# A change to a kernel

A Trainium2 kernel in raw Bass. Each change is traced through the code before it is run; then its result is given, and at the end why.

## The inputs

The reference program's inputs, by name, type and shape:

~~~text
x: float32 [8, 1024, 512]
condB_zX: float32 [8]
condB_zY: float32 [8]
condB_zR: float32 [8]
itok_B_0_2: int32 [8]
itok_B_0_7: int32 [8]
itok_B_0_6: int32 [8]
L1_cond_W1: float32 [512, 128]
L1_cond_b1: float32 [128]
L1_cond_v: float32 [128]
L2_cond_weight: float32 [8, 512, 512]
L2_cond_bias: float32 [8, 512]
L3_cond_down_w: float32 [8, 512, 128]
L3_cond_down_b: float32 [8, 128]
L3_cond_up_w: float32 [8, 128, 512]
L3_cond_up_b: float32 [8, 512]
L3_cond_ln_g: float32 [8, 512]
L3_cond_ln_b: float32 [8, 512]
~~~

## The kernel

This version passes the check below. Parts that the changes do not touch are left out, as marked.

~~~python
from contextlib import ExitStack
import numpy as np
import concourse.bass as bass
from concourse import mybir
F32 = mybir.dt.float32
F32R = mybir.dt.float32r
I32 = mybir.dt.int32
ALU = mybir.AluOpType
ACT = mybir.ActivationFunctionType
AX = mybir.AxisListType
P = 128
BIG = -1.0e30
EPS = 1e-5
TABLE = 4
Z_X, Z_Y, CENTRE, MINUS_R = range(TABLE)
def wait_past(eng, sem, count):
    if isinstance(count, int) and count <= 0:
        return
    eng.wait_ge(sem, count)
class Chain:
    def __init__(self, sem, per_batch):
        self.sem, self.per_batch, self.n = sem, per_batch, 0
# ... lines 23 to 30 left out
def build(nc, x, condB_zX, condB_zY, condB_zR, itok_B_0_2, itok_B_0_7, itok_B_0_6,
          L1_W1, L1_b1, L1_v, L2_w, L2_b, L3_dw, L3_db, L3_uw, L3_ub, L3_g, L3_b, out):
    B, S, D = x.shape
    A = L1_W1.shape[1]
    NJ = S // P
    KD = D // P
    NC = NJ // 2
# ... lines 38 to 42 left out
    YB, XB, OB = 3, 2, 4
    EDGE = 32
    with ExitStack() as ctx:
# ... lines 46 to 49 left out
        def sem(name):
            return ctx.enter_context(nc.semaphore(name))
        ident = sb("ident", [P, P])
# ... lines 53 to 57 left out
        raw3 = sb("raw3", [P, 3, B])
        iota_i = sb("iota_i", [P, NJ], I32)
        table = sb("table", [P, TABLE, B])
        xn = sb("xn", [P, NC, 2, D + 2])
        xu = sb("xu", [P, NC, 2, D])
        xd = sb("xd", [P, 2, 2, D])
# ... lines 64 to 80 left out
        wn_wd = sb("wn_wd", [P, KD + 1, D])
        wn = wn_wd[:, 0:KD, :]
        wd = wn_wd[:, KD, :].rearrange("p (k a) -> p k a", a=P)
        w_diagonal = wn_wd[:, :, :].rearrange("p k h -> p (k h)").rearrange("p (k h) -> p k h", h=D + P)[:, :, 0:P]
        wth = sb("wth", [P, KD, D], F32R)
        wtl = sb("wtl", [P, KD, D], F32R)
        vh = sb("vh", [P, KD, P], F32R)
        vl = sb("vl", [P, KD, P], F32R)
        wu = sb("wu", [P, D])
        wuh = sb("wuh", [P, 2, D], F32R)
        wul = sb("wul", [P, 2, D], F32R)
# ... lines 92 to 94 left out
        g_row = sb("g_row", [P, 2, D])
        start_row = sb("start_row", [P, 2, D])
        rest_row = sb("rest_row", [P, 2, D])
        up_row = sb("up_row", [P, D])
        zf = x2f[:, 0, :]
        zh = sb("zh", [P, S], F32R)
        zl = sb("zl", [P, S], F32R)
        x3 = sb("x3", [P, XB, D])
        o_sb = sb("o_sb", [P, OB, D])
# ... lines 104 to 108 left out
        ends = zh[0:2 * EDGE, :].rearrange("p (j m) -> p j m", m=P)
        edge_parts = zl[0:2 * EDGE, 0:D]
# ... lines 111 to 117 left out
        ys = [ps(f"y{i}", D) for i in range(YB)]
        NF = 5
        front_ps = ctx.enter_context(nc.psum_tensor("front_ps", [P, NF, 512], F32))
        pair_a = front_ps[:, 0:2, :].rearrange("p b n -> p (b n)")
        pair_b = front_ps[:, 2:4, :].rearrange("p b n -> p (b n)")
        cbank = front_ps[:, 4, :]
        hidden_ps = (cbank, pair_a[:, 0:512])
        scalars = pair_a[:, 0:3 * B]
# ... lines 126 to 131 stand in the diff
        GROUP_BANK = ((0, 1, 2), (3, 4, 2))
        GROUP_ORDER = (2, 0, 1)
        NG = len(GROUPS)
        off = [0]
        def cols(n):
            off[0] += n
            return small[:, off[0] - n:off[0]]
# ... lines 139 to 153 left out
        rows_taken = sem("rows_taken")
        const_made = sem("const_made")
        table_made = sem("table_made")
# ... lines 157 to 183 left out
        x1t_ready = sem("x1t_ready")
# ... lines 185 to 203 left out
        x2h_ready = sem("x2h_ready")
        x2l_ready = sem("x2l_ready")
        wn_ready = sem("wn_ready")
        v_ps = sem("v_ps")
        vh_ready = sem("vh_ready")
        vl_ready = sem("vl_ready")
        bz_ps = sem("bz_ps")
        bz_ready = sem("bz_ready")
        wt_ps = sem("wt_ps")
        wth_ready = sem("wth_ready")
        wtl_ready = sem("wtl_ready")
        wuh_ready = sem("wuh_ready")
        wul_ready = sem("wul_ready")
        g_loaded = [sem(f"g_loaded{q}") for q in range(2)]
        z_ps = sem("z_ps")
        zf_ready = sem("zf_ready")
        zl_ready = sem("zl_ready")
        y_ps = sem("y_ps")
        y_seeded = sem("y_seeded")
        x3_ready = sem("x3_ready")
# ... lines 224 to 233 left out
        dve_setup = sem("dve_setup")
        pool_own = sem("pool_own")
        x_loaded = [sem(f"x_loaded{c}") for c in range(NC)]
        above_loaded = [sem(f"above_loaded{c}") for c in range(NC)]
        below_added = [sem(f"below_added{c}") for c in range(NC)]
        base_stored = [sem(f"base_stored{i}") for i in range(XB)]
        stored = [sem(f"stored{i}") for i in range(OB)]
        LAST, FIRST_LAST = B - 1, 2
        CONST_DMAS, SCALAR_DMAS, EDGE_DMAS, CONST_MADE = 3, 3, 4, 3
        ABOVE_DMAS = [4] + [1] * (NC - 1)
        BELOW_DMAS = [1] * (NC - 1) + [4]
        def bank(b, t):
            return ys[(NJ * b + t) % YB]
        def half(h):
            return slice(h * HALF, (h + 1) * HALF)
        def blk(j):
            return slice(j * P, (j + 1) * P)
        def run(opening, first, steady, last):
            opening()
            first()
            for b in range(B - 2):
                steady(b, b + 1, b + 2, 1 - b % 2)
            steady(B - 2, B - 1, None, 1)
# ... lines 257 to 261 left out
        def _(sp):
            def col(a):
                return a.rearrange("(p o) -> p o", o=1)
            def load_first(c):
                r0 = c * 2 * P
                sp.dma_start(xn[:, c, :, 1:D + 1], x[0:1, r0:r0 + 2 * P, :].rearrange(
                    "b (j p) d -> p (b j) d", p=P)).then_inc(x_loaded[c], 16)
            def load_constants():
                sp.dma_start(w1[:, :, :], L1_W1.rearrange("(k p) a -> p k a", p=P)).then_inc(const_in, 16)
                sp.dma_start(b1_col[:, :], col(L1_b1)).then_inc(const_in, 16)
                sp.dma_start(v_col[:, :], col(L1_v)).then_inc(const_in, 16)
            def load_above(n, c):
                r0, size = c * 2 * P, 2 * P
                if n > 1:
                    sp.wait_ge(l0_done, NC * (n - 1) + c + 1)
                def get(dst, lo, hi):
# ... lines 278 to 282 left out
                    sp.dma_start(dst, src).then_inc(above_loaded[c], 16)
# ... lines 284 to 290 left out
            def load_own(n, c):
                r0 = c * 2 * P
                sp.wait_ge(l0_done, NC * (n - 1) + c + 1)
                sp.dma_start(xn[:, c, :, 1:D + 1], x[bass.ds(n, 1), r0:r0 + 2 * P, :].rearrange(
                    "b (j p) d -> p (b j) d", p=P)).then_inc(x_loaded[c], 16)
            def token(tok, n, count):
                return sp.value_load(tok.rearrange("(o b) -> o b", o=1)[:, bass.ds(n, 1)],
                                     min_val=0, max_val=count - 1)
# ... lines 299 to 304 stand in the diff
                    sp.dma_start(dst, a[bass.ds(token_value, 1), :].to_broadcast([P, D])).then_inc(row_loaded, 16)
                wait_past(sp, start_ready, n)
                wait_past(sp, rest_ready, n)
                fetch(up_row[:, :], L3_ub, profile)
                wait_past(sp, y_seeded, NJ * (n - 1))
                fetch(start_row[:, n % 2, :], L2_b, subject)
                wait_past(sp, x3_ready, NJ * (n - 1))
                fetch(rest_row[:, n % 2, :], L3_b, profile)
                wait_past(sp, wul_ready, n)
                sp.dma_start(wu[:, :], L3_uw[bass.ds(profile, 1), :, :].rearrange("s p h -> p (s h)")
# ... lines 315 to 321 stand in the diff
                sp.dma_start(wd, L3_dw[bass.ds(profile, 1), :, :].rearrange(
                    "s (k p) h -> p (s k) h", p=P)).then_inc(wt_loaded, 16)
                sp.dma_start(b_col[:, :], L2_b[bass.ds(subject, 1), :].rearrange(
                    "s (k p) -> p (s k)", p=P), allow_slow_non_contiguous=True).then_inc(wt_loaded, 16)
                wait_past(sp, bz_ready, n)
                sp.dma_start(bd_col[:, :], L3_db[bass.ds(profile, 1), :].rearrange("s p -> p s")
                             ).then_inc(wt_loaded, 16)
            def load_scale(n):
                profile = tokens[n][1]
                wait_past(sp, y_free, NJ * (n - 1))
                sp.dma_start(g_row[:, n % 2, :], L3_g[bass.ds(profile, 1), :].to_broadcast([P, D])
                             ).then_inc(g_loaded[n % 2], 16)
            def load_mask(n):
                kind = tokens[n][2]
                sp.wait_ge(const_made, 2)
                wait_past(sp, al_ready, n)
                sp.dma_start(mask[:, :], masks[:, bass.ds(kind, 1), :].rearrange("p o m -> p (o m)")
                             ).then_inc(mask_loaded, 16)
            def load_next(m, c):
                if m + 1 < B:
                    load_above(m + 1, c)
                    load_own(m + 1, c)
            def opening():
# ... lines 345 to 351 left out
                load_tokens(0)
# ... lines 353 to 362 left out
                load_tokens(1)
            def first():
                load_rows(1)
                load_scale(1)
                load_next(1, 0)
                load_mask(1)
                load_linear(1)
# ... lines 370 to 376 stand in the diff
                    load_scale(m)
                    load_next(m, 0)
                    load_mask(m)
                    load_linear(m)
# ... lines 381 to 388 stand in the diff
        @block.gpsimd
        def _(pool):
            own = [0]
            def link(ins):
                own[0] += 1
                ins.then_inc(pool_own, 1)
                pool.wait_ge(pool_own, own[0])
            def diagonals():
                link(pool.memset(strip, 0.0))
# ... lines 398 to 400 left out
                for part in range(2):
                    for side in range(2):
                        column = ends_f[:, :, side * (P - 1)]
                        ins = pool.affine_select(
                            out=column, in_=column, compare_op=ALU.not_equal, fill=1.0,
                            base=-EDGE * part - side * NJ, pattern=[[-1, NJ]], channel_multiplier=1)
                        if part + side < 2:
                            link(ins)
                ins.then_inc(ends_made, 1)
                pool.wait_ge(ends_made, 1)
                link(pool.memset(ident[:, :], 0.0))
                pool.affine_select(out=ident[:, :], in_=ident[:, :], compare_op=ALU.not_equal, fill=1.0,
                                   base=0, pattern=[[-1, P]], channel_multiplier=1).then_inc(const_made, 1)
            def constants():
                link(pool.memset(masks[:, :, :], 0.0))
                for kind, (op, sign) in enumerate(((ALU.is_ge, 1), (ALU.is_ge, -1), (ALU.not_equal, 1))):
                    own_block = masks[:, kind, 0:P]
                    link(pool.affine_select(out=own_block, in_=own_block, compare_op=op, fill=BIG,
                                            base=0, pattern=[[-sign, P]], channel_multiplier=sign))
                for kind, (op, sign) in enumerate(((ALU.is_gt, 1), (ALU.is_gt, -1), (ALU.not_equal, 1))):
                    pairs = masks[:, kind, P:P + NB].rearrange("p (a b) -> p a b", b=NJ)
                    link(pool.affine_select(out=pairs, in_=pairs, compare_op=op, fill=BIG, base=0,
                                            pattern=[[sign, NJ], [-sign, NJ]], channel_multiplier=0))
                count = [masks[:, kind, P + NB:MASK] for kind in range(3)]
                link(pool.iota(iota_i[:, :], pattern=[[P, NJ]], base=1, channel_multiplier=1))
                link(pool.tensor_copy(count[0], iota_i[:, :]))
                link(pool.tensor_scalar(count[1], count[0], -1.0, float(S + 1), ALU.mult, ALU.add))
                pool.memset(count[2], float(S - 1)).then_inc(const_made, 1)
                pool.memset(minus_half[:, :], -0.5).then_inc(const_made, 1)
            def add_below(m, c):
# ... lines 431 to 439 left out
                if c == NC - 1:
# ... lines 441 to 446 left out
            def left_and_right(m, c):
                pool.wait_ge(halo, NC * m + c + 1)
                wait_past(pool, l0_done, NC * m + c - 1)
                pool.tensor_tensor(xd[:, c % 2, :, :], xn[:, c, :, 0:D], xn[:, c, :, 2:D + 2],
# ... lines 451 to 455 left out
            def rest_difference(n):
                pool.wait_ge(row_loaded, 48 * n + 48)
                row = rest_row[:, n % 2, :]
                pool.tensor_tensor(row, row, up_row[:, :], ALU.subtract).then_inc(rest_ready, 1)
# ... lines 460 to 464 left out
            def finish(b, t):
                pool.wait_ge(scaled, NJ * b + t + 1)
                pool.wait_ge(base_stored[t % XB], 16 * (NJ // XB * b + t // XB) + 32)
                pool.dma_start(out[bass.ds(b, 1), blk(t), :].rearrange("b p d -> p (b d)"),
                               o_sb[:, t % OB, :], accum_op=ALU.add).then_inc(stored[t % OB], 16)
            def rest_up(n, q):
                pool.wait_ge(wuh_ready, n + 1)
                pool.tensor_tensor(wul[:, q, :], wu[:, :], wuh[:, q, :].bitcast(F32),
                                   ALU.subtract).then_inc(wul_ready, 1)
            def rest_x2(n, q, k):
                pool.wait_ge(x2h_ready, KD * n + k + 1)
                pool.wait_ge(x2s, NG * (KD * n + k + 1))
                pool.tensor_tensor(x2l[q][:, k, :], x2f[:, k % 2, :], x2h[q][:, k, :].bitcast(F32),
                                   ALU.subtract).then_inc(x2l_ready, 1)
# ... lines 479 to 553 left out
        def _(pe):
            mm = pe.matmul
            def split_product(dst, parts, first, last):
                for q, (lhs, rhs) in enumerate(parts):
                    ins = mm(dst, lhs, rhs, start=first and q == 0, stop=last and q == len(parts) - 1,
                             skip_group_check=True)
                return ins
            def transpose_x1(n, q, c):
# ... lines 562 to 568 stand in the diff
                    for j in range(2):
                        ins = pe.transpose(pair[:, k * 2 * P + j * P:k * 2 * P + (j + 1) * P],
                                           x1[q][:, k, 2 * c + j, :], ident[:, :])
                ins.then_inc(xt_ps, 1)
            def fill(bank):
                pe.wait_ge(edges_clear, 1)
                mm(bank, filler[:, 0:P], filler, start=True, stop=True).then_inc(rows_filled, 1)
            def keep_warm():
                pe.wait_ge(edges_clear, 1)
                mm(pair_b[:, 0:512], filler[:, 0:P], filler, start=True, stop=True)
            def spread_scalars():
                pe.wait_ge(scalars_in, 16 * SCALAR_DMAS)
# ... lines 581 to 591 stand in the diff
                mm(row_ps[t], ends[:, t, :], edge_parts, start=False, stop=True, skip_group_check=True
                   ).then_inc(rows_summed, 1)
            def score_hidden(n, q, h):
                pe.wait_ge(x1t_ready, NC * n + 2 * h + 2)
                if n == 0:
                    pe.wait_ge(const_in, 16 * CONST_DMAS)
# ... lines 598 to 604 stand in the diff
                ins.then_inc(h_ps, 1)
            def spread_scores(n, h):
                pe.wait_ge(th_ready, 2 * n + h + 1)
                pe.wait_ge(x1t_ready, NC * n + 3)
                mm(pair_b[:, half(h)], v_col[:, 0:1].to_broadcast([P, P]), th[:, half(h)], start=True, stop=True
                   ).then_inc(sc_ps, 1)
            def scores_by_row(n):
                pe.wait_ge(th_ready, 2 * n + 2)
                for j in range(NJ):
                    ins = mm(SN[:, j:j + 1], th[:, blk(j)], v_col[:, :], start=True, stop=True)
                ins.then_inc(sn_ps, 1)
            def down_through_w(n):
                pe.wait_ge(wn_ready, n + 1)
                pe.wait_ge(th_ready, 2 * n + 2)
                for hb in range(KD):
                    for ob in range(KD):
                        ins = mm(pair_a[:, blk(hb)], wn[:, ob, blk(hb)], wd[:, ob, :],
                                 start=ob == 0, stop=ob == KD - 1)
                ins.then_inc(v_ps, 1)
                for ob in range(KD):
                    ins = mm(BZ, wd[:, ob, :], b_col[:, ob:ob + 1], start=ob == 0, stop=ob == KD - 1)
                ins.then_inc(bz_ps, 1)
            def block_sums(n):
# ... lines 628 to 630 left out
                mm(ZG, ones[:, :], E_ROW, start=True, stop=True).then_inc(g_ps, 1)
            def transpose_w(n, part):
                if part == 0:
                    pe.wait_ge(x2s, KD * NG * (n + 1))
                for hb in W_PARTS[part]:
                    if hb == 3:
                        pe.wait_ge(zf_ready, 4 * n + 4)
                    for ob in range(KD):
# ... lines 639 to 644 stand in the diff
                pe.wait_ge(vl_ready, n + 1)
                pe.wait_ge(bz_ready, n + 1)
                for j in range(4 * h, 4 * h + 4):
                    ins = pe.transpose(pair_a[:, blk(j)], pn[:, blk(j)], ident[:, :])
                ins.then_inc(pt_ps, 1)
            def transpose_alpha(n):
                pe.wait_ge(al_ready, n + 1)
                pe.wait_ge(sb_read, 2 * n + 2)
                for j in range(NJ):
                    ins = pe.transpose(pair_b[:, blk(j)], AL[:, j:j + 1].to_broadcast([P, P]), ident[:, :])
                ins.then_inc(al_ps, 1)
            def pool_blocks(n, q, k, groups):
                for g in groups:
# ... lines 658 to 667 left out
                    for j in range(j0, j1):
                        o = (j - j0) * (P + 1)
                        ins = mm(front_ps[:, GROUP_BANK[k % 2][g], o:o + P + 1], x1[q][:, k, j, :],
# ... lines 671 to 679 left out
                            pe.wait_ge(x2l_ready, KD * n + k + 1)
                        ins = split_product(pair_a[:, half(h)], (
                            (vh[:, k, :], x2h[q][:, k, half(h)]), (vl[:, k, :], x2h[q][:, k, half(h)]),
                            (vh[:, k, :], x2l[q][:, k, half(h)])), k == 0, k == KD - 1)
                    if k == KD - 1:
                        ins.then_inc(z_ps, 1)
            def linear(b, q, t):
# ... lines 687 to 694 stand in the diff
                ins.then_inc(y_ps, 1)
            def adapter_up(b, q, t):
                y = bank(b, t)
                pe.wait_ge(x3_ready, NJ * b + t + 1)
                if t == 0:
                    pe.wait_ge(wul_ready, b + 1)
                if t % (NJ // 2) == 0:
                    pe.wait_ge(zl_ready, 2 * b + t // (NJ // 2) + 1)
                ins = split_product(y[:, :], (
                    (zh[:, blk(t)], wuh[:, q, :]), (zh[:, blk(t)], wul[:, q, :]),
                    (zl[:, blk(t)], wuh[:, q, :])), False, True)
                ins.then_inc(u_ps, 1)
            def opening():
                keep_warm()
                fill(ys[0][:, :])
                spread_scalars()
                keep_warm()
# ... lines 712 to 727 stand in the diff
                score_hidden(0, 0, 1)
# ... lines 729 to 736 stand in the diff
                transpose_alpha(0)
                pool_blocks(0, 0, 0, (1,))
                pool_blocks(0, 0, 0, (0,))
                pool_blocks(0, 0, 0, (2,))
                pool_blocks(0, 0, 1, (0, 1))
                pool_blocks(0, 0, 1, (2,))
                pool_blocks(0, 0, 2, (0, 1))
                pool_blocks(0, 0, 2, (2,))
# ... lines 745 to 753 stand in the diff
                linear(0, 0, 1)
                adapter_up(0, 0, 0)
                transpose_x1(1, 1, 2)
                transpose_x1(1, 1, 3)
                score_hidden(1, 1, 0)
                score_hidden(1, 1, 1)
                spread_scores(1, 0)
# ... lines 761 to 831 left out
        def _(act):
            def copy(dst, src):
                return act.activation(dst, src, ACT.Identity)
            def reflect(m, c):
                act.wait_ge(x_loaded[c], 16 * m + 16)
                copy(xn[:, c, :, 0:D + 2:D + 1], xn[:, c, :, 2:D:D - 3]).then_inc(halo, 1)
# ... lines 838 to 850 left out
            def scale_edges():
                act.wait_ge(table_made, 1)
                act.wait_ge(edges_in, 16 * EDGE_DMAS)
                zy = table[0:EDGE, Z_Y, 0:1]
                act.activation(edges_y, edges, ACT.Identity, scale=zy).then_inc(edges_scaled, 1)
                act.activation(edge_parts[0:EDGE, :], edges, ACT.Identity, scale=zy).then_inc(edges_split, 1)
            def square(c):
                act.wait_ge(x_loaded[c], 16)
# ... lines 859 to 864 stand in the diff
                for j in range(2):
                    act.activation(row_ps[2 * c + j], xd[:, c % 2, j, :], ACT.Identity,
                                   scale=scalar(Z_X, 0)).then_inc(rows_seeded, 1)
            def centre(m, c):
                act.wait_ge(around, NC * (m - 1) + c + 1)
                act.activation(xd[:, c % 2, :, :], xn[:, c, :, 1:D + 1], ACT.Identity,
                               bias=scalar(CENTRE, m), scale=scalar(MINUS_R, m)
                               ).then_inc(c_done, 1)
            def keep_x1t(n, q, c):
                act.wait_ge(xt_ps, NC * n + c + 1)
                wait_past(act, y_ps, NJ * (n - 2) + 2 * c + 2)
                pair = (pair_b, pair_a)[c % 2]
                copy(x1t[q][:, :, c * 2 * P:(c + 1) * 2 * P],
                     pair[:, :].rearrange("p (k q) -> p k q", k=KD)).then_inc(x1t_ready, 1)
# ... lines 879 to 887 left out
            def row_exps(n):
                act.wait_ge(negm_ready, n + 1)
                for j in range(NJ):
                    ins = act.activation(pn[:, blk(j)], pn[:, blk(j)], ACT.Exp, bias=NEGM[:, j:j + 1],
                                         accum_out=ZD[:, j:j + 1])
                ins.then_inc(p_exp, 1)
            def round_v(n):
                act.wait_ge(v_ps, n + 1)
                wait_past(act, z_ps, 2 * n)
                copy(vh[:, :, :], pair_a[:, 0:KD * P].rearrange("p (k q) -> p k q", k=KD)
# ... lines 898 to 907 stand in the diff
                copy(wuh[:, q, :], wu[:, :]).then_inc(wuh_ready, 1)
            def keep_p(n, h):
                act.wait_ge(pt_ps, 2 * n + h + 1)
                if h == 0:
                    copy(pt[:, :, P], E_ROW)
                copy(pt[:, 4 * h:4 * h + 4, 0:P], pair_a[:, half(h)].rearrange("p (j l) -> p j l", l=P)
                     ).then_inc(pt_ready, 1)
            def keep_alpha(n):
                act.wait_ge(al_ps, n + 1)
                wait_past(act, x2s, KD * NG * n)
                copy(alb[:, :], pair_b[:, :]).then_inc(alb_ready, 1)
            def round_x2(n, q, k):
                act.wait_ge(x2s, NG * (KD * n + k + 1))
                copy(x2h[q][:, k, :], x2f[:, k % 2, :]).then_inc(x2h_ready, 1)
            def adapter_relu(n, h):
                act.wait_ge(bz_ready, n + 1)
                act.wait_ge(z_ps, 2 * n + h + 1)
                wait_past(act, u_ps, NJ * n - NJ // 2 + h * (NJ // 2))
                act.activation(zf[:, half(h)], pair_a[:, half(h)], ACT.Relu,
                               bias=bz[:, 0:1]).then_inc(zf_ready, 1)
                act.activation(zh[:, half(h)], pair_a[:, half(h)], ACT.Relu,
                               bias=bz[:, 0:1]).then_inc(zf_ready, 1)
# ... lines 930 to 936 stand in the diff
            def scale(b, t):
                o = o_sb[:, t % OB, :]
                act.wait_ge(rstd_ready, NJ * b + t + 1)
                act.wait_ge(y_free, NJ * b + t + 1)
                act.activation(o, o, ACT.Identity, scale=rstd[:, t % OB:t % OB + 1]).then_inc(scaled, 1)
            def store_base(b, t):
                act.wait_ge(x3_ready, NJ * b + t + 1)
                act.dma_start(out[bass.ds(b, 1), blk(t), :].rearrange("b p d -> p (b d)"),
                              x3[:, t % XB, :]).then_inc(base_stored[t % XB], 16)
            def store_last(t):
                act.wait_ge(last_sum, t - FIRST_LAST + 1)
                act.dma_start(out[LAST:LAST + 1, blk(t), :].rearrange("b p d -> p (b d)"),
                              o_sb[:, t % OB, :]).then_inc(last_stored[t % OB], 16)
            def opening():
                load_scalars()
# ... lines 952 to 960 stand in the diff
                seed_rows(1)
                square(2)
                seed_rows(2)
                keep_x1t(0, 0, 0)
                square(3)
                seed_rows(3)
                keep_x1t(0, 0, 1)
                keep_x1t(0, 0, 2)
# ... lines 969 to 974 stand in the diff
                reflect(1, 0)
# ... lines 976 to 981 stand in the diff
                centre(1, 0)
                keep_p(0, 0)
                keep_p(0, 1)
                reflect(1, 3)
                keep_alpha(0)
                round_x2(0, 0, 0)
                seed(0, 0)
                round_x2(0, 0, 1)
                round_x2(0, 0, 2)
                round_x2(0, 0, 3)
                round_up(1, 1)
                centre(1, 1)
# ... lines 994 to 1003 stand in the diff
                seed(0, 1)
                keep_x1t(1, 1, 1)
                keep_x1t(1, 1, 2)
                keep_x1t(1, 1, 3)
                seed(0, 2)
                seed(0, 3)
# ... lines 1010 to 1014 left out
            def steady(b, n, m, q):
# ... lines 1016 to 1033 left out
                if m is not None:
                    centre(m, 0)
# ... lines 1036 to 1052 left out
                round_w(n, 0)
                if m is not None:
                    centre(m, 1)
# ... lines 1056 to 1061 left out
                round_w(n, 1)
                round_w(n, 2)
# ... lines 1064 to 1066 left out
                if m is not None:
                    centre(m, 2)
# ... lines 1069 to 1071 left out
                if m is not None:
                    centre(m, 3)
# ... lines 1074 to 1099 left out
            for q in range(OB):
                direct = len([t for t in range(FIRST_LAST, NJ) if t % OB == q])
                act.wait_ge(stored[q], 16 * (B * NJ // OB - direct) + 16)
                act.wait_ge(last_stored[q], 16 * direct)
        @block.vector
        def _(dve):
            front = Chain(dve_front, 13)
# ... lines 1107 to 1118 stand in the diff
                dve.memset(ends_f, 0.0).then_inc(edges_clear, 1)
# ... lines 1120 to 1125 stand in the diff
                link(dve.tensor_scalar(table[:, MINUS_R, :], zr, -1.0, None, ALU.mult))
                centre = table[:, CENTRE, :]
                link(dve.tensor_scalar(centre, zx, -2.0, 1.0, ALU.mult, ALU.add))
                link(dve.scalar_tensor_tensor(out=centre, in0=zy, scalar=-2.0, in1=centre,
                                              op0=ALU.mult, op1=ALU.add))
                dve.tensor_tensor(centre, centre, zr, ALU.add).then_inc(table_made, 1)
                dve.wait_ge(table_made, 1)
            def make_sides():
                dve.wait_ge(beside_made, 1)
                dve.tensor_scalar(beside, beside, scalar(Z_Y, 0), None, ALU.mult).then_inc(beside_made, 1)
                dve.wait_ge(beside_made, 2)
                dve.scalar_tensor_tensor(out=sides, in0=strip[:, 1:P + 1], scalar=scalar(CENTRE, 0),
                                         in1=beside, op0=ALU.mult, op1=ALU.add).then_inc(sides_made, 1)
            def make_ends():
                dve.wait_ge(ends_made, 1)
                dve.tensor_copy(ends, ends_f).then_inc(ends_ready, 1)
            def split_edges():
                dve.wait_ge(edges_scaled, 1)
                dve.wait_ge(edges_split, 1)
                dve.tensor_tensor(edge_parts[EDGE:2 * EDGE, :], edges_y, edge_parts[0:EDGE, :].bitcast(F32),
                                  ALU.subtract).then_inc(edges_split, 1)
            def add_sides(c):
                dve.wait_ge(halo, c + 1)
                wait_past(dve, rows_seeded, 2 * c - 2)
                dve.tensor_tensor(xd[:, c % 2, :, :], xn[:, c, :, 0:D], xn[:, c, :, 2:D + 2],
                                  ALU.add).then_inc(sides_added, 1)
            def add_around(m, c):
                dve.wait_ge(scaled_rows, NC * (m - 1) + c + 1)
                dve.wait_ge(pool_a, NC * (m - 1) + c + 1)
# ... lines 1155 to 1157 left out
            def first_diffuse(q, c):
                dve.wait_ge(squared, c + 1)
                for j in range(2):
                    dve.wait_ge(rows_summed, 2 * c + j + 1)
                    ins = dve.scalar_tensor_tensor(
# ... lines 1163 to 1165 left out
                    ins.then_inc(rows_taken, 1)
                dve.wait_ge(rows_taken, 2 * c + 2)
                dve.sem_inc(l0_done, 1)
            def times_x(m, c):
                dve.wait_ge(c_done, NC * (m - 1) + c + 1)
                dve.tensor_tensor(xd[:, c % 2, :, :], xd[:, c % 2, :, :], xn[:, c, :, 1:D + 1],
                                  ALU.mult).then_inc(own_done, 1)
            def diffuse(m, q, c):
                dve.wait_ge(own_done, NC * (m - 1) + c + 1)
# ... lines 1175 to 1179 left out
            def add_identity(n):
# ... lines 1181 to 1183 left out
                ident_all = ident[:, :].rearrange("p (o h) -> p o h", o=1).to_broadcast([P, KD, P])
                dve.tensor_tensor(w_diagonal, w_diagonal, ident_all, ALU.add).then_inc(wn_ready, 1)
# ... lines 1186 to 1197 left out
            def maxima(n):
# ... lines 1199 to 1207 left out
                front.mark(dve.tensor_tensor(ARG[:, 0:NJ], SN, MI, ALU.subtract))
# ... lines 1209 to 1211 left out
                front.mark(dve.tensor_tensor(by_j(ARG[:, NJ:NJ + NB]), by_j(KM), mcar_all, ALU.subtract))
# ... lines 1213 to 1215 left out
                dve.tensor_tensor(ARG[:, NJ + NB:], MCAR, M, ALU.subtract).then_inc(arg_ready, 1)
            def rest_v(n):
                dve.wait_ge(vh_ready, n + 1)
                dve.tensor_tensor(vl[:, :, :], pair_a[:, 0:KD * P].rearrange("p (k q) -> p k q", k=KD),
                                  vh[:, :, :].bitcast(F32), ALU.subtract).then_inc(vl_ready, 1)
# ... lines 1221 to 1240 left out
            def probabilities(n, h):
                for j in range(4 * h, 4 * h + 4):
                    ins = dve.scalar_tensor_tensor(out=pn[:, blk(j)], in0=pn[:, blk(j)],
                                                   scalar=RZ[:, j:j + 1], in1=ident[:, :],
                                                   op0=ALU.mult, op1=ALU.add)
                ins.then_inc(pn_ready, 1)
            def adapter_bias(n):
                dve.wait_ge(bz_ps, n + 1)
                wait_past(dve, zf_ready, 4 * n)
# ... lines 1250 to 1258 stand in the diff
                    sums = front_ps[:, GROUP_BANK[k % 2][g], 0:(j1 - j0) * (P + 1)].rearrange(
                        "p (o i c) -> p o i c", o=1, c=P + 1)[:, :, :, P]
                    ins = dve.tensor_tensor(prod[:, k % 2, :, j0:j1], sums.to_broadcast([P, NJ, j1 - j0]),
                                            by_j(KAP)[:, :, j0:j1], ALU.mult)
                ins.then_inc(products_made, 1)
            def carry(k):
                return CC[:, (k + 1) * NJ:(k + 2) * NJ]
# ... lines 1266 to 1268 left out
            def add_carry(n, k, g):
# ... lines 1270 to 1277 left out
                for j in range(j0, j1):
                    o = (j - j0) * (P + 1)
                    ins = dve.scalar_tensor_tensor(
                        out=x2f[:, k % 2, blk(j)], in0=alb[:, blk(j)], scalar=carry(k)[:, j:j + 1],
                        in1=front_ps[:, GROUP_BANK[k % 2][g], o:o + P], op0=ALU.mult, op1=ALU.add)
                ins.then_inc(x2s, 1)
            def rest_z(n, h):
                dve.wait_ge(zf_ready, 4 * n + 2 * h + 2)
                dve.tensor_tensor(zl[:, half(h)], zf[:, half(h)], zh[:, half(h)].bitcast(F32),
                                  ALU.subtract).then_inc(zl_ready, 1)
# ... lines 1288 to 1302 left out
            def subtract_mean(b, q, t):
                dve.wait_ge(g_loaded[b % 2], 16 * (b // 2) + 16)
                dve.scalar_tensor_tensor(out=o_sb[:, t % OB, :], in0=bank(b, t)[:, :],
                                         scalar=mv[:, t % OB, 0:1], in1=g_row[:, q, :],
                                         op0=ALU.subtract, op1=ALU.mult).then_inc(y_free, 1)
# ... lines 1308 to 1314 left out
                dve.tensor_tensor(x3[:, t % XB, :], bank(b, t)[:, :], rest_row[:, b % 2, :],
                                  ALU.add).then_inc(x3_ready, 1)
            def sum_last(t):
                dve.wait_ge(rstd_ready, NJ * LAST + t + 1)
                dve.wait_ge(x3_ready, NJ * LAST + t + 1)
                dve.wait_ge(y_free, NJ * LAST + t + 1)
                o = o_sb[:, t % OB, :]
# ... lines 1322 to 1330 stand in the diff
                add_sides(2)
                first_diffuse(0, 1)
                add_sides(3)
                first_diffuse(0, 2)
                first_diffuse(0, 3)
                add_identity(0)
                mask_scores(0, 0)
# ... lines 1338 to 1353 stand in the diff
                add_carry(0, 0, 0)
                add_carry(0, 0, 1)
                carry_products(0, 1)
                carry_sums(0, 1)
                add_carry(0, 1, 2)
                add_carry(0, 1, 0)
                add_carry(0, 1, 1)
# ... lines 1361 to 1363 left out
                add_carry(0, 2, 0)
                add_carry(0, 2, 1)
                carry_products(0, 3)
                carry_sums(0, 3)
                add_carry(0, 3, 2)
                add_carry(0, 3, 0)
                add_carry(0, 3, 1)
# ... lines 1371 to 1380 stand in the diff
                keep_x3(0, 0)
                diffuse(1, 1, 2)
                diffuse(1, 1, 3)
                rest_z(0, 1)
                moments(0, 0)
                subtract_mean(0, 0, 0)
# ... lines 1387 to 1390 left out
            def steady(b, n, m, q):
# ... lines 1392 to 1440 left out
                rest_w(n, 0)
# ... lines 1442 to 1451 left out
                rest_w(n, 1)
                rest_w(n, 2)
# ... lines 1454 to 1473 left out
            def last():
# ... lines 1475 to 1493 left out
                sum_last(5)
                subtract_mean(LAST, 1, 6)
                keep_x3(LAST, 7)
                sum_last(6)
                moments(LAST, 7)
                subtract_mean(LAST, 1, 7)
# ... lines 1500 to 1506 stand in the diff
        "L3_cond_down_b", "L3_cond_up_w", "L3_cond_up_b", "L3_cond_ln_g", "L3_cond_ln_b"]
def kernel(**inputs):
    import concourse.bacc as bacc
    from concourse.bass_utils import run_bass_kernel_spmd
    nc = bacc.Bacc("TRN2", target_bir_lowering=False, num_devices=1)
    arrays, args = {}, []
# ... lines 1513 to 1520 left out
~~~

## The check

Each version is built for the chip and then run in the instruction-level simulator with its race detector on. The run must end, and the outputs must be finite and agree with the reference within bounds. A version can fail by a data race, a semaphore race, a deadlock, NaN or inf, wrong values, a read of memory that it has not written, or a refusal by the build. The simulator fills memory that was never written with NaN and refuses most reads of bytes that still belong to an earlier tile.

## Change 1, to the kernel above

~~~diff
--- before.py
+++ after.py
@@ -126,6 +126,9 @@
         row_ps = [ys[0][:, :], ys[1][:, :], ys[2][:, :], cbank] * 2
         W_PARTS = ((0, 1), (2,), (3,))
         w_ps = (pair_b, cbank, pair_a[:, 0:D])
+        w0_ps = (ys[0], ys[1], ys[2], ys[0])
+        def w_parts(n):
+            return 3 * n + (1 if n else 0)
         SN, ZG = cbank[:, 0:NJ], cbank[:, NJ:2 * NJ]
         BZ = pair_a[:, 512:513]
         GROUPS = ((0, 3), (3, 6), (6, 8))
@@ -299,6 +302,9 @@
             tokens = {}
             def load_tokens(n):
                 tokens[n] = (token(itok_B_0_7, n, NSUB), token(itok_B_0_6, n, NPROF), token(itok_B_0_2, n, 3))
+            def load_next_tokens(n):
+                if n < B:
+                    load_tokens(n)
             def load_rows(n):
                 subject, profile, _ = tokens[n]
                 def fetch(dst, a, token_value):
@@ -315,7 +321,7 @@
                              ).then_inc(up_loaded, 16)
             def load_linear(n):
                 subject, profile, _ = tokens[n]
-                wait_past(sp, wt_ps, 3 * n)
+                wait_past(sp, wt_ps, w_parts(n))
                 wait_past(sp, bz_ps, n)
                 sp.dma_start(wn, L2_w[bass.ds(subject, 1), :, :].rearrange(
                     "s (k p) h -> p (s k) h", p=P)).then_inc(wt_loaded, 16)
@@ -370,7 +376,7 @@
                 load_next(1, 1)
                 load_next(1, 2)
                 load_next(1, 3)
-                load_tokens(2)
+                load_next_tokens(2)
             def steady(b, n, m, q):
                 if m is not None:
                     load_rows(m)
@@ -381,8 +387,7 @@
                     load_next(m, 1)
                     load_next(m, 2)
                     load_next(m, 3)
-                    if m + 1 < B:
-                        load_tokens(m + 1)
+                    load_next_tokens(m + 1)
             def last():
                 pass
             run(opening, first, steady, last)
@@ -562,7 +567,7 @@
                 if n == 0:
                     pe.wait_ge(const_made, 1)
                 pe.wait_ge(l0_done, NC * n + c + 1)
-                wait_past(pe, *((wtl_ready, 3 * n - 2), (wtl_ready, 3 * n), (x1t_ready, NC * n + 1),
+                wait_past(pe, *((wtl_ready, w_parts(n) - 2), (wtl_ready, w_parts(n)), (x1t_ready, NC * n + 1),
                                 (x1t_ready, NC * n + 2))[c])
                 pair = (pair_b, pair_a)[c % 2]
                 for k in range(KD):
@@ -581,11 +586,12 @@
                 pe.wait_ge(ones_made, 1)
                 mm(scalars, ones[0:1, :], raw3[0:1, :, :].rearrange("p q b -> p (q b)"), start=True, stop=True
                    ).then_inc(scalars_ps, 1)
-            def sum_rows(t):
+            def sum_sides(t):
                 pe.wait_ge(rows_seeded, t + 1)
                 if t == 0:
                     pe.wait_ge(sides_made, 1)
                 mm(row_ps[t], sides, xn[:, t // 2, t % 2, 1:D + 1], start=False, stop=False, skip_group_check=True)
+            def sum_ends(t):
                 if t == 0:
                     pe.wait_ge(ends_ready, 1)
                     pe.wait_ge(edges_split, 2)
@@ -598,7 +604,7 @@
                     pe.wait_ge(rows_taken, NJ)
                 if h == 0:
                     wait_past(pe, x2s, KD * NG * n)
-                    wait_past(pe, wtl_ready, 3 * n - 1)
+                    wait_past(pe, wtl_ready, w_parts(n) - 1)
                 for k in range(KD):
                     ins = mm(hidden_ps[h], w1[:, k, :], x1t[q][:, k, half(h)],
                              start=k == 0, stop=k == KD - 1)
@@ -639,6 +645,14 @@
                         ins = pe.transpose(w_ps[part][:, (hb - W_PARTS[part][0]) * D + ob * P:
                                                       (hb - W_PARTS[part][0]) * D + (ob + 1) * P],
                                            wn[:, ob, blk(hb)], ident[:, :])
+                ins.then_inc(wt_ps, 1)
+            def transpose_first_w(hb):
+                pe.wait_ge(wn_ready, 1)
+                pe.wait_ge(rows_taken, NJ)
+                if hb == 3:
+                    pe.wait_ge(wtl_ready, 1)
+                for ob in range(KD):
+                    ins = pe.transpose(w0_ps[hb][:, blk(ob)], wn[:, ob, blk(hb)], ident[:, :])
                 ins.then_inc(wt_ps, 1)
             def transpose_p(n, h):
                 pe.wait_ge(pn_ready, 2 * n + h + 1)
@@ -687,8 +701,8 @@
                 y = bank(b, t)
                 pe.wait_ge(y_seeded, NJ * b + t + 1)
                 for k in range(KD):
-                    if t == 0 and k != 1:
-                        pe.wait_ge(wtl_ready, 3 * b + (1, 1, 2, 3)[k])
+                    if t == 0 and (k != 1 or b == 0):
+                        pe.wait_ge(wtl_ready, w_parts(b) + ((1, 1, 2, 3) if b else (1, 2, 3, 4))[k])
                     ins = split_product(y[:, :], (
                         (x2h[q][:, k, blk(t)], wth[:, k, :]), (x2h[q][:, k, blk(t)], wtl[:, k, :]),
                         (x2l[q][:, k, blk(t)], wth[:, k, :])), False, k == KD - 1)
@@ -712,16 +726,24 @@
                 fill(ys[1][:, :])
                 fill(ys[2][:, :])
                 fill(cbank)
-                sum_rows(0)
-                sum_rows(1)
-                sum_rows(2)
-                sum_rows(3)
+                sum_sides(0)
+                sum_sides(1)
+                sum_ends(0)
+                sum_sides(2)
+                sum_ends(1)
+                sum_sides(3)
+                sum_ends(2)
+                sum_ends(3)
                 transpose_x1(0, 0, 0)
-                sum_rows(4)
-                sum_rows(5)
+                sum_sides(4)
+                sum_ends(4)
+                sum_sides(5)
+                sum_ends(5)
                 transpose_x1(0, 0, 1)
-                sum_rows(6)
-                sum_rows(7)
+                sum_sides(6)
+                sum_ends(6)
+                sum_sides(7)
+                sum_ends(7)
                 transpose_x1(0, 0, 2)
                 transpose_x1(0, 0, 3)
                 score_hidden(0, 0, 0)
@@ -729,8 +751,12 @@
                 spread_scores(0, 0)
                 spread_scores(0, 1)
                 scores_by_row(0)
+                transpose_first_w(0)
+                transpose_first_w(1)
+                transpose_first_w(2)
                 down_through_w(0)
                 block_sums(0)
+                transpose_first_w(3)
                 transpose_p(0, 0)
             def first():
                 transpose_p(0, 1)
@@ -745,9 +771,6 @@
                 pool_blocks(0, 0, 3, (0, 1))
                 pool_blocks(0, 0, 3, (2,))
                 adapter_down(0, 0)
-                transpose_w(0, 0)
-                transpose_w(0, 1)
-                transpose_w(0, 2)
                 transpose_x1(1, 1, 0)
                 linear(0, 0, 0)
                 transpose_x1(1, 1, 1)
@@ -859,6 +882,7 @@
                 wait_past(act, l0_done, c - 1)
                 act.activation(square0[:, c % 2, :, :], xn[:, c, :, 1:D + 1], ACT.Square).then_inc(squared, 1)
             def seed_rows(c):
+                act.wait_ge(table_made, 1)
                 act.wait_ge(sides_added, c + 1)
                 act.wait_ge(rows_filled, min(2 * c + 2, 4))
                 wait_past(act, l0_done, c - 1)
@@ -898,10 +922,13 @@
                      ).then_inc(vh_ready, 1)
             def round_w(n, part):
                 lo, hi = W_PARTS[part][0], W_PARTS[part][-1] + 1
-                act.wait_ge(wt_ps, 3 * n + part + 1)
+                act.wait_ge(wt_ps, w_parts(n) + part + 1)
                 wait_past(act, y_ps, NJ * n)
                 copy(wth[:, lo:hi, :], w_ps[part].rearrange("p (k q) -> p k q", k=hi - lo)
                      ).then_inc(wth_ready, 1)
+            def round_first_w(hb):
+                act.wait_ge(wt_ps, hb + 1)
+                copy(wth[:, hb, :], w0_ps[hb][:, :]).then_inc(wth_ready, 1)
             def round_up(n, q):
                 act.wait_ge(up_loaded, 16 * n + 16)
                 wait_past(act, y_free, NJ * (n - 1))
@@ -930,7 +957,7 @@
             def seed(b, t):
                 act.wait_ge(start_ready, b + 1)
                 if NJ * b + t < YB:
-                    act.wait_ge(rows_taken, NJ)
+                    act.wait_ge(wtl_ready, (4, 2, 3)[t])
                 else:
                     act.wait_ge(y_free, NJ * b + t - YB + 1)
                 copy(bank(b, t)[:, :], start_row[:, b % 2, :]).then_inc(y_seeded, 1)
@@ -952,9 +979,9 @@
                 load_edges()
                 reflect(0, 0)
                 square(0)
-                scale_edges()
                 reflect(0, 1)
                 seed_rows(0)
+                scale_edges()
                 reflect(0, 2)
                 square(1)
                 reflect(0, 3)
@@ -969,6 +996,9 @@
                 keep_x1t(0, 0, 3)
                 hidden(0, 0)
                 hidden(0, 1)
+                round_first_w(0)
+                round_first_w(1)
+                round_first_w(2)
                 round_up(0, 0)
             def first():
                 small_exps(0)
@@ -976,6 +1006,7 @@
                 reflect(1, 1)
                 row_exps(0)
                 round_v(0)
+                round_first_w(3)
                 reflect(1, 2)
                 scale_rows(1, 0)
                 scale_rows(1, 1)
@@ -994,10 +1025,7 @@
                 scale_rows(1, 2)
                 scale_rows(1, 3)
                 adapter_relu(0, 0)
-                round_w(0, 0)
                 adapter_relu(0, 1)
-                round_w(0, 1)
-                round_w(0, 2)
                 centre(1, 2)
                 keep_x1t(1, 1, 0)
                 centre(1, 3)
@@ -1107,12 +1135,7 @@
             back = Chain(dve_back, NJ)
             def by_j(a):
                 return a.rearrange("p (a b) -> p a b", b=NJ)
-            def make_table():
-                made = [0]
-                def link(ins):
-                    made[0] += 1
-                    ins.then_inc(dve_setup, 1)
-                    dve.wait_ge(dve_setup, made[0])
+            def clear_tiles():
                 dve.memset(filler, 0.0).then_inc(edges_clear, 1)
                 dve.memset(edges, 0.0).then_inc(edges_clear, 1)
                 dve.memset(ones[:, :], 1.0).then_inc(ones_made, 1)
@@ -1120,6 +1143,12 @@
                 dve.wait_ge(strip_made, 1)
                 dve.tensor_tensor(beside, strip[:, 0:P], strip[:, 2:P + 2],
                                   ALU.add).then_inc(beside_made, 1)
+            def write_table():
+                made = [0]
+                def link(ins):
+                    made[0] += 1
+                    ins.then_inc(dve_setup, 1)
+                    dve.wait_ge(dve_setup, made[0])
                 dve.wait_ge(scalars_ps, 1)
                 zx, zy, zr = (scalars[:, q * B:(q + 1) * B] for q in range(3))
                 link(dve.tensor_copy(table[:, Z_X:Z_Y + 1, :], scalars[:, 0:2 * B].rearrange("p (q b) -> p q b", b=B)))
@@ -1250,9 +1279,13 @@
                 dve.tensor_tensor(bz[:, :], BZ, bd_col[:, :], ALU.add).then_inc(bz_ready, 1)
             def rest_w(n, part):
                 lo, hi = W_PARTS[part][0], W_PARTS[part][-1] + 1
-                dve.wait_ge(wth_ready, 3 * n + part + 1)
+                dve.wait_ge(wth_ready, w_parts(n) + part + 1)
                 dve.tensor_tensor(wtl[:, lo:hi, :], w_ps[part].rearrange("p (k q) -> p k q", k=hi - lo),
                                   wth[:, lo:hi, :].bitcast(F32), ALU.subtract).then_inc(wtl_ready, 1)
+            def rest_first_w(hb):
+                dve.wait_ge(wth_ready, hb + 1)
+                dve.tensor_tensor(wtl[:, hb, :], w0_ps[hb][:, :], wth[:, hb, :].bitcast(F32),
+                                  ALU.subtract).then_inc(wtl_ready, 1)
             def carry_products(n, k):
                 dve.wait_ge(p_mm, KD * n + k + 1)
                 for g, (j0, j1) in enumerate(GROUPS):
@@ -1322,9 +1355,10 @@
                 dve.scalar_tensor_tensor(out=o, in0=o, scalar=rstd[:, t % OB:t % OB + 1], in1=x3[:, t % XB, :],
                                          op0=ALU.mult, op1=ALU.add).then_inc(last_sum, 1)
             def opening():
+                add_sides(0)
+                write_table()
+                make_sides()
                 make_ends()
-                add_sides(0)
-                make_sides()
                 split_edges()
                 add_sides(1)
                 first_diffuse(0, 0)
@@ -1338,16 +1372,20 @@
                 mask_scores(0, 1)
             def first():
                 maxima(0)
+                rest_first_w(0)
+                rest_first_w(1)
                 adapter_bias(0)
                 block_weights(0)
                 row_weights(0)
                 rest_v(0)
+                rest_first_w(2)
                 probabilities(0, 0)
                 probabilities(0, 1)
                 add_around(1, 0)
                 add_around(1, 1)
                 times_x(1, 0)
                 diffuse(1, 1, 0)
+                rest_first_w(3)
                 carry_products(0, 0)
                 carry_sums(0, 0)
                 add_carry(0, 0, 2)
@@ -1371,10 +1409,7 @@
                 times_x(1, 1)
                 add_around(1, 2)
                 diffuse(1, 1, 1)
-                rest_w(0, 0)
-                rest_w(0, 1)
                 add_around(1, 3)
-                rest_w(0, 2)
                 times_x(1, 2)
                 rest_z(0, 0)
                 times_x(1, 3)
@@ -1500,7 +1535,7 @@
                 sum_last(7)
             for slot in range(XB):
                 dve.sem_inc(base_stored[slot], 16)
-            make_table()
+            clear_tiles()
             run(opening, first, steady, last)
 _INS = ["x", "condB_zX", "condB_zY", "condB_zR", "itok_B_0_2", "itok_B_0_7", "itok_B_0_6",
         "L1_cond_W1", "L1_cond_b1", "L1_cond_v", "L2_cond_weight", "L2_cond_bias", "L3_cond_down_w",
~~~

### Trace

1. The diff, hunk by hunk.
- New `w0_ps = (ys[0], ys[1], ys[2], ys[0])`, and `w_parts(n)` = 0, 4, 7, 10...
- `load_next_tokens` guards token loads.
- `load_linear`, `transpose_x1` and `score_hidden` count `wt_ps`/`wtl_ready` with `w_parts`.
- `sum_rows` is split into `sum_sides` and `sum_ends`, which are interleaved on PE.
- New `transpose_first_w(hb)` puts W parts into the y banks. Batch 0's `transpose_w` calls are removed.
- `linear` waits for 1, 2, 3, 4 in batch 0.
- `seed_rows` gains a `table_made` wait, and `scale_edges` moves after `seed_rows(0)`.
- `round_first_w` and `rest_first_w` replace `round_w(0, ..)` and `rest_w(0, ..)`.
- `seed` waits for `wtl_ready` (4, 2, 3) instead of `rows_taken`.
- `make_table` is split into `clear_tiles` and `write_table`, with `add_sides(0)` first.

2. Do the counts agree? Batch 0 gives `wt_ps`, `wth_ready` and `wtl_ready` four increments, later batches three. For n=1, `transpose_x1` waits for 2 (c=0) and 4 (c=1). For n=2 it waits for 5 and 7, where 5 is batch 1's part 0 in `pair_b` and 7 is its part 2 in `pair_a`. `score_hidden` at n=2 waits for 6, which is part 1 in `cbank`. For n=0 all are <= 0 and `wait_past` skips them. `load_linear(1)` waits for `wt_ps` 4 and `bz_ps` 1, so every PE read of `wn` and `wd` is done. `linear` at b=1 waits for 4 + (1,.,2,3) = 5, 6, 7. The counts hold for a middle batch and the last one.

3. Startup cycle? DVE `add_sides(0)` needs `halo` 1, from ACT `reflect(0, 0)`, which stands before any table wait. `write_table` then needs `scalars_ps`; PE reaches it after `edges_clear`, incremented in `clear_tiles`. ACT `seed_rows(0)` needs `table_made`, `sides_added` 1 and `rows_filled` 2, none of which needs a later ACT instruction. `scale_edges` follows, and `split_edges` on DVE needs it before `add_sides(1)`. PE `sum_ends(0)` waits for `edges_split` 2, which comes without `seed_rows(1)`. PE `sum_sides(2)` waits for `rows_seeded` 3, from `seed_rows(1)` after `sides_added` 2; DVE reaches `add_sides(1)` before `first_diffuse(0, 0)`. No cycle.

4. Does the interleave spoil an open sum? Rows 0 to 3 lie in ys0, ys1, ys2 and cbank, and all these matmuls have `start=False`. Row 4 returns to ys0 only after `seed_rows(2)`, gated by `l0_done` 1. `sum_ends(t)` follows its `sum_sides(t)` in PE order and inherits the `rows_seeded` wait. Sound.

5. Bank ordering of the W parts. `pe.wait_ge(rows_taken, NJ)` places the ys0, ys1 and ys2 writes after all eight DVE reads. ACT's copy waits for `wt_ps` hb+1, and DVE waits for `wth_ready` hb+1. Part 3 reuses ys0 behind `wtl_ready` 1, which implies that ACT's copy and DVE's subtraction of part 0 are complete. `seed(0,0)` waits for 4 (part 3 in ys0), `seed(0,1)` for 2 (ys1) and `seed(0,2)` for 3 (ys2). No collision and no unordered access.

6. Can the new waits lock? PE part 0 needs `wn_ready`, from `add_identity(0)` in DVE's opening. ACT's parts 0 to 2 need PE, which has only `th_ready` from the earlier `hidden` calls to meet. DVE does `maxima(0)` first, with inputs from `spread_scores` and `scores_by_row`, both before the transposes. PE's part 3 waits for DVE part 0. ACT's part 3 follows `round_v(0)`; PE has issued `down_through_w(0)` by then. DVE's part 3 follows `diffuse(1, 1, 0)`, whose ACT inputs `scale_rows` and `centre(1, 0)` stand after `round_first_w(3)` and do not need DVE's part 3. The waits of `block_sums`, `maxima` and `row_weights` are partly left out, but their relative order is unchanged. No cycle in the printed lines.

7. What state do the y banks carry into `seed`? `copy(bank(b, t)[:, :], start_row[...])` on ACT writes the bias row into PSUM, and `linear` accumulates onto it; its `split_product(..., False, k == KD - 1)` starts no group. The Trainium skill's PSUM page states that ScalarE and VectorE writes leave the has_written bits alone, and that a matmul without `first_mm` adds where the bit is set and overwrites where it is clear. So `seed` works only if all 512 columns have their bits set beforehand.

8. Before the change, `fill(ys[i])` ran a 512-column matmul with `start=True`, setting every column's bit. The row sums used `start=False`, and no transpose went to ys. The old `w_ps` is pair_b, cbank and pair_a, where nothing is seeded after a transpose. So the old bits were all set at `seed(0, 0)`.

9. And now? `transpose_first_w(1)` issues four `pe.transpose` calls into ys1, at columns 0:128, 128:256, 256:384 and 384:512. Does a transpose start a group? Every existing use depends on overwriting: `transpose_x1`, `transpose_p`, `transpose_alpha` and `transpose_w` reuse pair_a, pair_b and cbank after matmuls have set their bits. An fp32 transpose carrying `first_mm` clears the bits of the whole 2 KiB bank in the quadrants it writes, all four here, and then sets only its own 128 columns. The same page notes that packed transposes with 0x1 are fine because nothing accumulates afterwards. Data survives, so `round_first_w` and `rest_first_w` read the right W.

10. After ob=3, ys1 has bits set only on columns 384 to 511. The same holds for ys2, and for ys0 after part 3. Is there a later PE write that sets the rest before `linear`? ys belongs to no other printed call between (`transpose_p`, `pool_blocks`, `adapter_down` use pair_a, pair_b, front banks). None closes it.

11. Run `linear(0, 0, 0)`: ACT has written `start_row` to all of ys0. The first matmul (k=0, `vh`-style high part `x2h` × `wth`) has start False. Columns 0 to 383 have clear bits and are overwritten, so the seed is lost; columns 384 to 511 add. That matmul sets all bits, so the other eleven products accumulate properly. Tiles t=0, 1 and 2 of batch 0 are hit alike. Tile 3 returns to ys0 with all bits set and is right, as are later batches.

12. Would the alternative, a transpose without the start flag, help? ys0's bits are then set from the row sums, so W would be added onto stale sums and `wth` would be wrong. Either reading gives finite wrong data.

13. Weight of the findings. Ordering, counts and progress hold. The lost seed (in `start_row`) on 384 of 512 columns of three tiles in batch 0 happens on every schedule. It raises no error and yields finite numbers that feed the mean, the norm and the base sum. The remaining doubt is whether the simulator clears bits bank-wide as silicon does, and how large the bias is against the bound. The forecast is wrong values.

Verdict before the run: it gives wrong values (chance of passing: 23 in 100).

### Result

The version failed with a data race.

~~~text
PsumBankConflict: PSUM bank conflict (core 0): PE WRITE(front_ps) and the earlier Activation READ(front_ps) both use PSUM bank 3, partitions 0-31, and nothing orders them: the earlier instruction is Activation instruction #68 and engine PE is only synchronized with Activation instructions through #65.
Prior Instruction I-4537 : ACT Activation out=[dt.float32r@zh_set:[[1024, 128], [1, 512]]] in=[dt.float32@front_ps_set:[[2560, 128], [1, 512]], dt.float32@bz_set:[[1, 128], [1, 1]], 1, 0] func=ActivationFunctionType.Relu  update:S[zf_ready]++1
Current Instruction I-1827 :  PE Matmult wait:S[wtl_ready]>=4 out=[dt.float32@front_ps_set:[[2560, 128], [1, 128]]] in=[dt.float32@ident_set:[[128, 128], [1, 128]], dt.float32@x11_set+256:[[4096, 128], [1, 128]]] start_tensor_calc=True stop_tensor_calc=True is_transpose=True tile_size=(128, 128) tile_position=(0, 0) 
~~~

## Trying a fix

The PE write waits for `wtl_ready` >= 4 and reads `x11_set+256`, so it is `transpose_x1(1, 1, 1)` writing `pair_a`. ACT #68 is the second activation of `adapter_relu(0, 0)`, `pair_a` into `zh`; PE knows ACT only through #65. Before the change, `transpose_w(0, 2)` waited for `zf_ready` 4. The diff removes that call, and count 4 now comes from the early `rest_first_w(3)`, before either relu. The repair must order c=1 after both relus, since half 1 is in `pair_a` too; a wait in `transpose_x1` serves every batch. Steps 9 to 11 also hold: the message shows transposes start a group, so `transpose_first_w` leaves bits set on 128 columns and the seeds are lost. Identity matmuls with one start per bank keep W and set all 512.

~~~diff
--- before.py
+++ after.py
@@ -570,4 +570,6 @@
                 wait_past(pe, *((wtl_ready, w_parts(n) - 2), (wtl_ready, w_parts(n)), (x1t_ready, NC * n + 1),
                                 (x1t_ready, NC * n + 2))[c])
+                if c == 1:
+                    wait_past(pe, zf_ready, 4 * n)
                 pair = (pair_b, pair_a)[c % 2]
                 for k in range(KD):
@@ -653,5 +655,6 @@
                     pe.wait_ge(wtl_ready, 1)
                 for ob in range(KD):
-                    ins = pe.transpose(w0_ps[hb][:, blk(ob)], wn[:, ob, blk(hb)], ident[:, :])
+                    ins = mm(w0_ps[hb][:, blk(ob)], wn[:, ob, blk(hb)], ident[:, :],
+                             start=ob == 0, stop=ob == KD - 1, skip_group_check=True)
                 ins.then_inc(wt_ps, 1)
             def transpose_p(n, h):
~~~

`zf_ready` reaches 4 after both relus of batch 0, which need `adapter_down(0, 0)` and nothing from `transpose_x1(1, 1, 1)`, so the wait adds no cycle; later batches already met it in `transpose_w`. The identity matmuls produce the same blocks, and the later three overwrite where the first cleared the bits. The risks are another order that the removed calls carried into a left-out line, and fp32 matmul rounding. Passing is the likelier outcome. Chance of passing: 77 in 100.

The patched version passed the check.

The pass confirms the two edits together under the simulator's check; neither was run alone, and the patched version was not run on a chip. The `zf_ready` wait cures the reported race. In later batches it repeats what `transpose_w` already waited for, so it adds no order there. The early W work and its y banks are kept; only its transposes become identity matmuls. That the seed loss would have failed the check is not shown.

## Why change 1 failed

The rule that decides the case is that two engines' accesses to one PSUM bank and quadrant must be ordered; it comes from the message and the Trainium skill's PSUM page. Before the change, `if hb == 3: pe.wait_ge(zf_ready, 4 * n + 4)` in `transpose_w` protected these reads. On a chip, accesses that met would raise a collision error and return wrong reads, and a transpose that landed before the read would replace z.

The trace in hindsight. Step 2 matched the renumbered counts to the increments, but a correct count need not guard the same reads. Step 5 examined only the y banks, and step 13's "Ordering, counts and progress hold" is false as to ordering. Step 1 listed the removed `transpose_w` calls without the waits inside them.

The seed fault of steps 7 to 11 is separate and fits the PSUM page. The message's `start_tensor_calc=True` on a transpose supports step 9 and rules out step 12's alternative. Its numerical effect was not run by itself. In the patched version the first matmul of each W part clears the bank's bits, and the four together set all 512 columns before `seed` writes there.

To carry over. When a call is removed or its work moves to other PSUM banks, list each wait inside it and each read its old semaphore implied, then check that the next writer of the old bank is still ordered after those reads. A renumbered wait with the right count does not show this.
